# A change to a kernel

A Trainium2 kernel in raw Bass. Each change is traced through the code before it is run; then its result is given, and at the end why.

## The inputs

The reference program's inputs, by name, type and shape:

~~~text
x: float32 [2, 1024, 256]
ctx_1024: float32 [2, 77, 256]
L0_attn_g1: float32 [256]
L0_attn_Wq: float32 [1024, 256]
L0_attn_Wkv: float32 [128, 256]
L0_attn_Wout: float32 [256, 1024]
L0_attn_g2: float32 [256]
L0_xattn_W_q: float32 [256, 256]
L0_xattn_b_q: float32 [256]
L0_xattn_W_k: float32 [256, 256]
L0_xattn_b_k: float32 [256]
L0_xattn_W_v: float32 [256, 256]
L0_xattn_b_v: float32 [256]
L0_xattn_W_out: float32 [256, 256]
L0_xattn_b_out: float32 [256]
L0_ffn_w_router: float32 [256, 4]
L0_ffn_w_v: float32 [4, 256, 2048]
L0_ffn_w_proj: float32 [4, 1024, 256]
~~~

## The kernel

This version passes the check below. Parts that the changes do not touch are left out, as marked.

~~~python
from contextlib import ExitStack
import concourse.bass as bass
from concourse import mybir
F32 = mybir.dt.float32
F32R = mybir.dt.float32r
I32 = mybir.dt.int32
ACT = mybir.ActivationFunctionType
ALU = mybir.AluOpType
AX = mybir.AxisListType
P = 128
BATCH, SEQ, DIM = 2, 1024, 256
TOKENS = BATCH * SEQ
TILES = TOKENS // P
TPB = SEQ // P
CH = DIM // P
HEADS, DH = 16, 64
GROUPS = 4
HPG = HEADS // GROUPS
QKV = HEADS * DH + 2 * DH
NQ = 3
QB = QKV // NQ
HPB = QB // DH
CTX, CPAD = 77, 80
XH, XD = 16, 16
HK = XH * CPAD
HKC = HK // P
SB = 4 * CPAD
EXP, HID = 4, 1024
SORTED = TOKENS // P + EXP - 1
ROW = DIM + 1
EPS = 1e-5
SIM_SCALE = 16.0
NEG = -1e30
RING = 4
KV = TPB + 2
XS = 4
WB = 3
STAGES = [
    ("xattn_out", 0, -3, 0.00), ("heads_out", 3, -1, 0.02), ("z2_turn", 0, -2, 0.04),
    ("q_turn", 0, 1, 0.06), ("q_turn", 1, 1, 0.09), ("out_turn", 0, -1, 0.12), ("out_turn", 1, -1, 0.14),
    ("x2_logits", 0, -3, 0.15), ("q_turn", 2, 1, 0.17), ("norm_x", 0, 2, 0.19),
    ("q_turn", 3, 1, 0.21), ("q_turn", 4, 1, 0.23),
    ("heads_out", 0, 0, 0.26), ("out_proj", 0, -1, 0.27), ("z_turn", 0, 2, 0.30),
    ("scores", 0, -2, 0.33), ("scores", 1, -2, 0.37), ("xa_norm", 0, -1, 0.39),
    ("scores", 2, -2, 0.41), ("scores", 3, -2, 0.45),
    ("qkv", 0, 2, 0.48), ("x1_stats", 0, -1, 0.50), ("heads_out", 1, 0, 0.51), ("qkv", 1, 2, 0.53),
    ("probs_exp", 0, -2, 0.55), ("qkv", 2, 2, 0.57), ("z2_norm", 0, -1, 0.59), ("qkv_squares", 0, 2, 0.61),
    ("probs_sum", 0, -2, 0.63), ("qkv_sums", 0, 2, 0.66), ("probs_norm", 0, -2, 0.69),
    ("heads_out", 2, 0, 0.76), ("q_norm", 0, 2, 0.80), ("probs_turn", 0, -2, 0.83),
    ("q_high", 0, 2, 0.86), ("probs_turn", 1, -2, 0.88), ("q_low", 0, 2, 0.92), ("probs_turn", 2, -2, 0.94),
]
READER = {
    "z_turn": ["act"], "qkv": ["act"] * 3, "q_turn": ["act", "dve", "act", "dve", "act"],
    "heads_out": ["dve"] * 4, "out_turn": ["act"] * 2, "out_proj": ["dve"], "z2_turn": ["act"],
    "scores": ["dve"] * 4, "probs_turn": ["act", "dve", "act"], "xattn_out": ["dve"],
}
LN = 4
AHEAD = 3
LATER = {"pe": 0, "dve": 2, "act": 3, "pool": 3}
IDLE_POSITIONS = 8
FIRST_SLOT, LAST_SLOT = -2, TILES - 1 + 3
def plan_steps():
    steps, start = [], []
    for t in range(TILES):
        for g in range(GROUPS):
            start.append(len(steps))
            steps += [(t, g, j) for j in range(t % TPB + 1)]
    start.append(len(steps))
    return steps, start
def plan_side(start, freed):
    positions, side = [], []
    counts = {e: sum(1 for q, _ in freed if q == e) for e in ("act", "dve")}
    for slot in range(FIRST_SLOT, LAST_SLOT + 1):
        if 0 <= slot < TILES:
            ks = list(range(start[GROUPS * slot], start[GROUPS * (slot + 1)]))
        else:
            ks = [None] * IDLE_POSITIONS
        here = [[] for _ in ks]
        for name, part, shift, at in sorted(STAGES, key=lambda s: s[3]):
            t = slot + shift
            if not 0 <= t < TILES:
                continue
            job = None
            if name in READER:
                e = READER[name][part]
                counts[e] += 1
                job = len(freed)
                freed.append((e, counts[e]))
            here[int(at * len(ks))].append((name, part, t, job))
        positions += ks
        side += here
    return positions, side
def build(nc, x, wqkv_t, wout_t, g1, g2, ctx_t, xwq, xwk_t, xwv_t, xwout_t, biases, xbout,
          wr_t, w_v, w_proj, out):
    steps, group_start = plan_steps()
    N_STEPS = len(steps)
    setup = [("kv", m) for m in range(4)]
    for b in range(BATCH):
        setup += [("g", b, c, n) for c in range(CH) for n in range(4)]
        setup += [("bias", b, n) for n in range(4)]
        setup += [("v", b, n) for n in range(HKC)]
    freed = []
    for s in setup:
        e = "dve" if s[0] == "kv" else "act"
        freed.append((e, 1 + sum(1 for q, _ in freed if q == e)))
    positions, side = plan_side(group_start, freed)
    group_end = {group_start[n + 1] - 1: n for n in range(len(group_start) - 1)}
    job_of = {(name, part, t): job for here in side for name, part, t, job in here}
    N_SIDE = len(freed)
    x_rows = x.rearrange("(t p) d -> p t d", p=P)
    with ExitStack() as keep:
        def sem(name):
            return keep.enter_context(nc.semaphore(name))
        def sb(ctx, name, shape, dt=F32):
            return ctx.enter_context(nc.sbuf_tensor(name, shape, dt))
        under = ExitStack()
        fz = sb(under, "fz", [P, DIM])
        fzh = sb(under, "fzh", [P, CH, P], F32R)
        fzl = sb(under, "fzl", [P, CH, P], F32R)
        gate = sb(under, "gate", [P, 2, HID])
        hT = sb(under, "hT", [P, HID // P, P])
        under.close()
        xall = sb(keep, "xall", [P, TILES, ROW])
        ident = sb(keep, "ident", [P, P])
        half = sb(keep, "half", [P, HEADS + 2])
        logits = sb(keep, "logits", [P, TILES, EXP])
        pos_i = sb(keep, "pos_i", [P, TILES], I32)
        expert_i = sb(keep, "expert_i", [P, SORTED + 1], I32)
        tri = sb(keep, "tri", [P, P])
        ones = sb(keep, "ones", [P, P])
        pad_row = sb(keep, "pad_row", [P, ROW])
        idnum = sb(keep, "idnum", [P, TILES], I32)
        early = ExitStack()
        wqkv = sb(early, "wqkv", [P, CH, QKV])
        wout = sb(early, "wout", [P, HEADS * DH // P, DIM])
        g1c = sb(early, "g1c", [P, CH])
        g2b = sb(early, "g2b", [P, DIM])
        boutb = sb(early, "boutb", [P, DIM])
        wrb = sb(early, "wrb", [P, EXP, DIM])
        G = [sb(early, f"G{b}", [P, CH, HK]) for b in range(BATCH)]
        BI = [sb(early, f"BI{b}", [P, HK], F32R) for b in range(BATCH)]
        VP = [sb(early, f"VP{b}", [P, HKC, DIM]) for b in range(BATCH)]
        pick = sb(early, "pick", [P, P], F32R)
        stat = sb(early, "stat", [P, TILES, 6])
        mv = sb(early, "mv", [P, TILES, 2])
        rin = sb(early, "rin", [P, TILES])
        rstd = sb(early, "rstd", [P, TILES])
        floor = sb(early, "floor", [P, HEADS + 2])
        rn = sb(early, "rn", [P, HEADS + 2])
        temp = ExitStack()
# ... lines 151 to 157 left out
        kvT = sb(temp, "kvT", [P, 4, BATCH, CPAD])
        own = sb(temp, "own", [P, 8, CPAD])
        kbd = sb(temp, "kbd", [P, CH, 8, CPAD])
        vbd = sb(temp, "vbd", [P, CH, 8, CPAD])
# ... lines 162 to 230 left out
        S = [keep.enter_context(nc.psum_tensor(f"S{n}", [P, 512], F32)) for n in range(AHEAD)]
        O = [keep.enter_context(nc.psum_tensor(f"O{n}", [P, 512], F32)) for n in range(2)]
        W = [keep.enter_context(nc.psum_tensor(f"W{n}", [P, 512], F32)) for n in range(WB)]
        HT = [W[2], S[2]]
        sorted_rows = nc.dram_tensor("sorted_rows", [SORTED * P, ROW], F32, kind="Internal").ap()
# ... lines 236 to 320 left out
        def freed_wait(eng, job):
            if job >= WB:
                who, n = freed[job - WB]
                eng.wait_ge(act_freed if who == "act" else dve_freed, n)
        def store(pool, n):
            pool.wait_ge(res_ready, n + 1)
            pool.indirect_dma_start(out=out, out_offset=bass.IndirectOffsetOnAxis(
                ap=xs[:, n % XS, DIM:ROW].bitcast(I32), axis=0), in_=res[:, n % 2, :], in_offset=None,
                bounds_check=TOKENS - 1, oob_is_err=False).then_inc(stored[n % 2], 16)
        def program(engine):
            for n in range(len(positions) + LATER[engine]):
                k = positions[n] if n < len(positions) else None
                m = n - LATER[engine]
                yield k, side[m] if m >= 0 else []
        def freed_count(name, part, t):
            return freed[job_of[name, part, t]][1]
        def job_count(name, part, t):
            return job_of[name, part, t] + 1
        @block.sync
        def _(sp):
            for b in range(BATCH):
                sp.dma_start(xall[:, b * TPB:(b + 1) * TPB, 0:DIM], x_rows[:, b * TPB:(b + 1) * TPB, :])\
                    .then_inc(x_in[b], 16)
            sp.dma_start(wk[:], xwk_t.rearrange("(c p) n -> p c n", p=P)).then_inc(wk_in, 16)
            sp.dma_start(wv[:], xwv_t.rearrange("(c p) n -> p c n", p=P)).then_inc(wk_in, 16)
            sp.dma_start(ctxs[:], ctx_t.rearrange("(c p) n -> p c n", p=P)).then_inc(wk_in, 16)
            sp.dma_start(bcol[:], biases).then_inc(wk_in, 16)
            sp.dma_start(wq2[:], xwq.rearrange("(c p) n -> p c n", p=P)).then_inc(wk_in, 16)
            sp.dma_start(wo2[:], xwout_t.rearrange("(c p) n -> p c n", p=P)).then_inc(wk_in, 16)
            sp.dma_start(wout[:], wout_t.rearrange("(c p) n -> p c n", p=P)).then_inc(wo_in, 16)
            sp.wait_ge(consts, 14)
            for n in range(SORTED):
                sp.dma_start(sorted_rows[n * P:(n + 1) * P, :], pad_row[:]).then_inc(pad_out, 16)
            sp.wait_ge(logit_ready, TILES)
            sp.wait_ge(act_done, 1)
            sp.wait_ge(pe_done, 1)
            for n in range(EXP * CH):
                e, c = n // CH, n % CH
                if n >= 2:
                    sp.wait_ge(wlo_ready, n - 1)
                sp.dma_start(raw[:, n % 2, :], w_v[e, c * P:(c + 1) * P, :]).then_inc(raw_in[n % 2], 16)
                if c == 0:
                    sp.dma_start(wps[:, e], w_proj[e].rearrange("(c p) n -> p c n", p=P)).then_inc(ffn_w, 16)
            sp.wait_ge(scattered, 16 * TILES)
            for n in range(SORTED):
                if n >= XS:
                    sp.wait_ge(stored[(n - XS) % 2], 16 * ((n - XS) // 2 + 1))
                sp.dma_start(xs[:, n % XS, :], sorted_rows[n * P:(n + 1) * P, :]).then_inc(xs_in[n % XS], 16)
        @block.gpsimd
        def _(pool):
            nc.gpsimd.memset(ident[:], 0.0).then_inc(consts, 1)
            nc.gpsimd.memset(tri[:], 1.0).then_inc(consts, 1)
            nc.gpsimd.memset(own[:], 1.0).then_inc(consts, 1)
            nc.gpsimd.memset(rowm[:], 0.0).then_inc(consts, 1)
            nc.gpsimd.memset(half[:], -0.5).then_inc(consts, 1)
# ... lines 376 to 381 left out
            nc.gpsimd.affine_select(out=tri[:], in_=tri[:], compare_op=ALU.is_gt, fill=0.0, base=0,
                                    pattern=[[1, P]], channel_multiplier=-1).then_inc(consts, 1)
            nc.gpsimd.affine_select(out=own[:], in_=own[:], compare_op=ALU.is_ge, fill=0.0, base=0,
                                    pattern=[[-XD, 8], [0, CPAD]], channel_multiplier=1).then_inc(own_ok, 1)
            for n in range(2):
                nc.gpsimd.affine_select(out=rowm[:, n:n + 1], in_=rowm[:, n:n + 1], compare_op=ALU.not_equal,
                                        fill=1.0, base=-n, pattern=[[0, 1]], channel_multiplier=1).then_inc(consts, 1)
            pool.wait_ge(own_ok, 1)
            nc.gpsimd.affine_select(out=own[:], in_=own[:], compare_op=ALU.is_ge, fill=0.0, base=XD - 1,
                                    pattern=[[XD, 8], [0, CPAD]], channel_multiplier=-1).then_inc(own_ok, 1)
            nc.gpsimd.iota(xall[:, :, DIM:ROW].bitcast(I32), pattern=[[P, TILES], [0, 1]], base=0,
# ... lines 393 to 399 left out
            pool.wait_ge(rows_in, 48)
            nc.gpsimd.partition_broadcast(g2b[:], g2b[0:1, :]).then_inc(spread, 1)
            nc.gpsimd.partition_broadcast(boutb[:], boutb[0:1, :]).then_inc(spread, 1)
            nc.gpsimd.partition_broadcast(wrb[:].rearrange("p e n -> p (e n)"),
                                          wrb[0:1].rearrange("p e n -> p (e n)")).then_inc(spread, 1)
            pool.wait_ge(stats_in, 1)
            nc.gpsimd.tensor_tensor(rstd[:], rin[:], half[:, 0:TILES], ALU.pow).then_inc(rstd_ok, 1)
            n_root = 0
            def root():
                nonlocal n_root
                n_root += 1
                pool.wait_ge(ln_step, n_root)
                if n_root > LN:
                    pool.wait_ge(ln_step, n_root)
                nc.gpsimd.tensor_tensor(rs2[:, n_root % LN, :], ri2[:, n_root % LN, :], half[:, 0:1], ALU.pow).then_inc(ln_root, 1)
            for k, stages in program("pool"):
                if k is not None and steps[k][2] == steps[k][0] % TPB:
                    pool.wait_ge(p_ready, k + 1)
                    blk = pr[:, k % RING, :].rearrange("p (h q) -> p h q", h=HPG)
                    nc.gpsimd.affine_select(out=blk, in_=blk, compare_op=ALU.is_ge, fill=0.0, base=0,
                                            pattern=[[0, HPG], [1, P]], channel_multiplier=-1).then_inc(masked, 1)
                for name, part, t, job in stages:
                    if name == "qkv_sums":
                        pool.wait_ge(ssc_ready, t + 1)
                        if t >= 1:
                            pool.wait_ge(qn_ready, t)
                        nc.gpsimd.tensor_tensor(rn[:, 0:HEADS + 1], ssc[:, 0:HEADS + 1], half[:, 0:HEADS + 1],
                                                ALU.pow).then_inc(rn_ready, 1)
                    elif name == "q_low":
                        pool.wait_ge(qhi_ready, t + 1)
                        pool.wait_ge(qlo_ready, t + 1)
                        if t >= KV:
                            pool.wait_ge(pv_done, group_start[GROUPS * TPB * ((t - KV) // TPB + 1)])
                        vs = t % KV
                        nc.gpsimd.tensor_copy(vhi[:, vs, 0:DH], qhl[:, HEADS + 1, 0, :].bitcast(F32)).then_inc(v_ready, 1)
                        nc.gpsimd.tensor_copy(vlo[:, vs, 0:DH], qhl[:, HEADS + 1, 1, :].bitcast(F32)).then_inc(v_ready, 1)
                    elif name == "out_proj":
                        root()
                    elif name == "xa_norm":
                        pool.wait_ge(xa_ready, t + 1)
                        nc.gpsimd.tensor_tensor(xa[:], xa[:], g2b[:], ALU.mult).then_inc(xa_step, 1)
                        pool.wait_ge(xa_step, t + 1)
                        nc.gpsimd.tensor_tensor(xall[:, t, 0:DIM], xall[:, t, 0:DIM], xa[:], ALU.add)\
                            .then_inc(x1_ready, 1)
                    elif name == "x1_stats":
                        root()
                    elif name == "z2_norm":
                        pool.wait_ge(z2_ready, t + 1)
                        nc.gpsimd.tensor_tensor(xall[:, t, 0:DIM], xall[:, t, 0:DIM], boutb[:], ALU.add)\
                            .then_inc(x1b_ready, 1)
                    elif name == "probs_norm":
                        pool.wait_ge(rsm_ready, t + 1)
                        nc.gpsimd.tensor_tensor(sc[:], sc[:], rsm[:].unsqueeze(2).broadcast_to([P, XH, CPAD]),
                                                ALU.mult).then_inc(pn_ready, 1)
                    elif name == "xattn_out":
                        root()
            pool.wait_ge(pad_out, 16 * SORTED)
            pool.wait_ge(x2_ready, TILES)
            pool.wait_ge(logit_ready, TILES)
            nc.gpsimd.iota(tnum_i[:], pattern=[[1, SORTED + 1]], base=0, channel_multiplier=0).then_inc(tile_num, 1)
            pool.wait_ge(pos_ready, 1)
            for t in range(TILES):
                pool.indirect_dma_start(out=sorted_rows, out_offset=bass.IndirectOffsetOnAxis(ap=pos_i[:, t:t + 1], axis=0),
                                        in_=xall[:, t, :], in_offset=None).then_inc(scattered, 16)
            for n in range(SORTED):
                pool.wait_ge(f_step, n + 1)
                nc.gpsimd.tensor_tensor(frs[:], fri[:], half[:, 0:1], ALU.pow).then_inc(f_root, 1)
                if n >= 2:
                    store(pool, n - 2)
            store(pool, SORTED - 2)
            store(pool, SORTED - 1)
            for n in range(2):
                pool.wait_ge(stored[n], 16 * ((SORTED - n + 1) // 2))
        @block.scalar
        def _(act):
            carried = set()
            def carry_off(G_):
                if G_ in carried or (G_ == len(group_start) - 2 and False):
                    return
                carried.add(G_)
                act.wait_ge(pv_done, group_start[G_ + 1])
                if G_ >= 2:
                    act.wait_ge(rl_ready, G_ - 1)
                nc.scalar.copy(oT[0:DH + 1, G_ % 2, :], O[G_ % 2][0:DH + 1, :]).then_inc(ot_ready, 1)
            act.dma_start(wqkv[:], wqkv_t.rearrange("(c p) n -> p c n", p=P)).then_inc(w_in, 16)
            act.dma_start(g1c[:], g1).then_inc(w_in, 16)
            for job, s in enumerate(setup):
                if s[0] == "kv":
                    continue
                act.wait_ge(side_ready, job + 1)
                w = W[job % WB]
                if s[0] == "g":
                    _, b, c, n = s
                    nc.scalar.copy(G[b][:, c, n * SB:(n + 1) * SB], w[:, 0:SB]).then_inc(act_freed, 1)
                elif s[0] == "bias":
                    _, b, n = s
                    if b > 0 and n == 0:
                        act.wait_ge(bias_step, 5 * b)
                    nc.scalar.copy(braw[:, n * SB:(n + 1) * SB], w[:, 0:SB]).then_inc(act_freed, 1)
                else:
                    _, b, n = s
                    nc.scalar.copy(VP[b][:, n, :], w[:, 0:DIM]).then_inc(act_freed, 1)
            seen_last = False
            for k, stages in program("act"):
                seen_last = seen_last or k == N_STEPS - 1
                if k is not None:
                    act.wait_ge(s_ready, k + 1)
                    if k >= RING:
                        act.wait_ge(pl_ready, k - RING + 1)
                    nc.scalar.activation(pr[:, k % RING, :], S[k % AHEAD][:], ACT.Exp, scale=SIM_SCALE)\
                        .then_inc(p_ready, 1)
                    if k - AHEAD in group_end:
                        carry_off(group_end[k - AHEAD])
                for name, part, t, job in stages:
                    if name == "z_turn":
                        act.wait_ge(side_ready, job + 1)
                        if t >= 1:
                            act.wait_ge(side_ready, job_count("qkv", 2, t - 1))
                        nc.scalar.copy(zT[:].rearrange("p c n -> p (c n)"), W[job % WB][:, 0:DIM]).then_inc(act_freed, 1)
                    elif name == "qkv":
                        act.wait_ge(side_ready, job + 1)
                        if t >= 1 and part == 0:
                            act.wait_ge(qn_ready, t)
                            act.wait_ge(sq_ready, t)
                        nc.scalar.copy(qraw[:, part * QB:(part + 1) * QB], W[job % WB][:, 0:QB]).then_inc(act_freed, 1)
                    elif name == "qkv_squares":
                        act.wait_ge(act_freed, freed_count("qkv", 2, t))
                        if t >= 1:
                            act.wait_ge(ss_ready, t)
                        nc.scalar.activation(sq[:], qraw[:], ACT.Square).then_inc(sq_ready, 1)
                    elif name == "q_high":
                        act.wait_ge(qn_ready, t + 1)
                        if t >= 1:
                            act.wait_ge(side_ready, job_count("q_turn", 4, t - 1))
                            act.wait_ge(v_ready, 2 * t)
                            act.wait_ge(kdup_ready, 2 * t)
                        nc.scalar.copy(qhl[:, :, 0, :], qn[:]).then_inc(qhi_ready, 1)
                    elif name == "q_turn" and part in (0, 2):
                        act.wait_ge(side_ready, job + 1)
                        if t >= 2:
                            act.wait_ge(s_ready, group_start[GROUPS * (t - 1)])
                        nc.scalar.copy(qT[t % 2][:, 4 * part:4 * part + 4, :].rearrange("p h q -> p (h q)"),
                                       W[job % WB][:]).then_inc(act_freed, 1)
                    elif name == "q_turn" and part == 4:
                        act.wait_ge(side_ready, job + 1)
                        if t >= KV:
                            act.wait_ge(s_ready, group_start[GROUPS * TPB * ((t - KV) // TPB + 1)])
                        nc.scalar.copy(kT[:, t % KV].rearrange("p a k -> p (a k)"), W[job % WB][:, 0:2 * P])\
                            .then_inc(act_freed, 1)
                    elif name == "out_turn":
                        act.wait_ge(side_ready, job + 1)
                        if t >= 1 and part == 0:
                            act.wait_ge(side_ready, job_count("out_proj", 0, t - 1))
                        nc.scalar.copy(onT[:, 4 * part:4 * part + 4, :].rearrange("p c q -> p (c q)"), W[job % WB][:])\
                            .then_inc(act_freed, 1)
                    elif name == "z2_turn":
                        act.wait_ge(side_ready, job + 1)
                        if t >= 1:
                            act.wait_ge(side_ready, job_count("scores", 3, t - 1))
                        nc.scalar.copy(z2T[:].rearrange("p c n -> p (c n)"), W[job % WB][:, 0:DIM]).then_inc(act_freed, 1)
                    elif name == "probs_exp":
                        act.wait_ge(sc_ready, t + 1)
                        nc.scalar.activation(sc[:], sc[:], ACT.Exp).then_inc(pe_ready, 1)
                    elif name == "probs_turn" and part != 1:
                        act.wait_ge(side_ready, job + 1)
                        if t >= 1 and part == 0:
                            act.wait_ge(side_ready, job_count("xattn_out", 0, t - 1))
                        c = min(4, HKC - 4 * part)
                        nc.scalar.copy(pT[:, 4 * part:4 * part + c, :].rearrange("p c q -> p (c q)"),
                                       W[job % WB][:, 0:c * P]).then_inc(act_freed, 1)
                if k is None and seen_last:
                    for e in sorted(group_end):
                        if e > N_STEPS - 1 - AHEAD and group_end[e] not in carried:
                            carry_off(group_end[e])
            act.wait_ge(act_freed, max(n for e, n in freed if e == "act"))
            act.wait_ge(pe_ready, TILES)
            act.wait_ge(qhi_ready, TILES)
            act.sem_inc(act_done, 1)
            for n in range(EXP * CH):
                act.wait_ge(raw_in[n % 2], 16 * (n // 2 + 1))
                nc.scalar.copy(whi[:, n // CH, n % CH, :], raw[:, n % 2, :]).then_inc(whi_ready, 1)
            def rows_high(n):
                act.wait_ge(f_turn, n + 1)
                if n >= 1:
                    act.wait_ge(up_ready, 2 * n)
                nc.scalar.copy(fzh[:].rearrange("p c n -> p (c n)"), W[0][:, 0:DIM]).then_inc(fzh_ready, 1)
            def hidden_out(n):
                for c in range(2):
                    act.wait_ge(h_turned, 2 * n + c + 1)
                    if n >= 1 and c == 0:
                        act.wait_ge(down_ready, n)
                    nc.scalar.copy(hT[:, 4 * c:4 * c + 4, :].rearrange("p c q -> p (c q)"), HT[c][:]).then_inc(hT_ready, 1)
            rows_high(0)
            for n in range(SORTED):
                act.wait_ge(up_ready, 2 * n + 1)
                if n >= 2:
                    act.wait_ge(h_turned, 2 * (n - 1))
                for c in range(2):
                    nc.scalar.activation(gate[:, n % 2, c * 512:(c + 1) * 512], S[c][:], ACT.Silu).then_inc(gate_ready, 1)
                if n + 1 < SORTED:
                    rows_high(n + 1)
                if n >= 1:
                    hidden_out(n - 1)
            hidden_out(SORTED - 1)
        @block.vector
        def _(dve):
            n_ln = 0
            n_used = 0
            n_self = 0
            def own_step(ins):
                nonlocal n_self
                n_self += 1
                ins.then_inc(ln_self, 1)
                dve.wait_ge(ln_self, n_self)
            def root_of(src):
                nonlocal n_ln
                n_ln += 1
                n = n_ln % LN
                own_step(nc.vector.bn_stats(st2[:], src))
                own_step(nc.vector.bn_aggr(mv2[:, n, :], st2[:]))
                if n_ln > LN:
                    dve.wait_ge(ln_root, n_ln - LN)
                nc.vector.tensor_scalar(ri2[:, n, :], mv2[:, n, 1:2], EPS, None, ALU.add).then_inc(ln_step, 1)
            def normed(out_, src):
                nonlocal n_used
                n_used += 1
                dve.wait_ge(ln_root, n_used)
                return nc.vector.tensor_scalar(out_, src, mv2[:, n_used % LN, 0:1], rs2[:, n_used % LN, :],
                                               ALU.subtract, ALU.mult)
            nc.vector.memset(floor[:, 0:HEADS], 3.90625e-27).then_inc(dconst, 1)
            nc.vector.memset(floor[:, HEADS:HEADS + 2], 1e-24).then_inc(dconst, 1)
            nc.vector.memset(rn[:], 1.0).then_inc(dconst, 1)
            nc.vector.memset(kvT[:], 0.0).then_inc(dconst, 1)
            nc.vector.memset(braw[:], 0.0).then_inc(dconst, 1)
            dve.wait_ge(dconst, 5)
            for t in range(TILES):
                dve.wait_ge(x_in[t // TPB], 16)
                nc.vector.bn_stats(stat[:, t, :], xall[:, t, 0:DIM]).then_inc(stats_ok, 1)
            for t in range(TILES):
                dve.wait_ge(stats_ok, t + 1)
                nc.vector.bn_aggr(mv[:, t, :], stat[:, t, :]).then_inc(stats_ok, 1)
            dve.wait_ge(stats_ok, 2 * TILES)
            nc.vector.tensor_scalar(rin[:], mv[:, :, 1], 1.0 + EPS, EPS * EPS, ALU.mult, ALU.add).then_inc(stats_in, 1)
            dve.wait_ge(w_in, 32)
            for c in range(CH):
                nc.vector.tensor_scalar(wqkv[:, c, :], wqkv[:, c, :], g1c[:, c:c + 1], None, ALU.mult).then_inc(wq_scaled, 1)
            dve.wait_ge(wk_in, 16 * 6)
            for m in range(CH):
                nc.vector.tensor_copy(bqb[:, m, :], bcol[:, 0, m:m + 1].broadcast_to([P, P])).then_inc(bd_ready, 1)
            for m in range(4):
                dve.wait_ge(side_ready, m + 1)
                src = W[m % WB][:, 0:BATCH * CTX].rearrange("p (b k) -> p b k", b=BATCH)
                nc.vector.tensor_scalar(kvT[:, m, :, 0:CTX], src, bcol[:, 1 + m // CH, m % CH:m % CH + 1],
                                        0.25 if m < CH else 1.0, ALU.add, ALU.mult).then_inc(dve_freed, 1)
            dve.wait_ge(dve_freed, 4)
            dve.wait_ge(own_ok, 2)
            dve.wait_ge(consts, 14)
            for b in range(BATCH):
                if b > 0:
                    dve.wait_ge(side_ready, 4 + 22 * b)
                for m in range(CH):
                    for dst, src in ((kbd, m), (vbd, CH + m)):
                        nc.vector.tensor_tensor(dst[:, m], own[:], kvT[:, src, b, :].unsqueeze(1).broadcast_to([P, 8, CPAD]),
                                                ALU.mult).then_inc(bd_ready, 1)
                dve.wait_ge(act_freed, 22 * b + 12)
# ... lines 665 to 670 left out
                dve.wait_ge(bias_step, 5 * b + 3)
                nc.vector.tensor_scalar(blo[:], blo[:], rowm[:, 1:2], None, ALU.mult).then_inc(bias_step, 1)
                dve.wait_ge(bias_step, 5 * b + 4)
                nc.vector.scalar_tensor_tensor(out=BI[b][:], in0=bhi[:].bitcast(F32), scalar=rowm[:, 0:1], in1=blo[:],
                                               op0=ALU.mult, op1=ALU.add).then_inc(bias_step, 1)
            nc.vector.tensor_scalar(pick[:], ones[:], rowm[:, 0:1], rowm[:, 1:2], ALU.mult, ALU.add).then_inc(bias_step, 1)
            dve.wait_ge(bias_step, 5 * BATCH + 1)
            dve.wait_ge(side_ready, len(setup))
            dve.wait_ge(act_freed, len(setup) - 4)
            nc.vector.memset(vhi[:, :, DH:DH + 2].bitcast(F32), 1.0).then_inc(dconst, 1)
            nc.vector.memset(vlo[:, :, DH:DH + 2].bitcast(F32), 0.0).then_inc(dconst, 1)
            dve.wait_ge(rstd_ok, 1)
            diag = 0
            for k, stages in program("dve"):
                if k is not None:
                    t, _, j = steps[k]
                    if j == t % TPB:
# ... lines 688 to 695 left out
                    nc.vector.tensor_tensor(pl[:, k % RING, :], pr[:, k % RING, :], ph[:, k % RING, :].bitcast(F32),
                                            ALU.subtract).then_inc(pl_ready, 1)
                for name, part, t, job in stages:
                    if name == "norm_x":
                        if t >= 2:
# ... lines 701 to 703 left out
                    elif name == "qkv_sums":
                        dve.wait_ge(sq_ready, t + 1)
                        if t >= 1:
                            dve.wait_ge(ssc_ready, t)
                        nc.vector.tensor_reduce(ss[:], sq[:].rearrange("p (h d) -> p h d", d=DH), AX.X, ALU.add)\
                            .then_inc(ss_ready, 1)
                        dve.wait_ge(ss_ready, t + 1)
                        if t >= 1:
                            dve.wait_ge(rn_ready, t)
                        nc.vector.tensor_tensor(ssc[:], ss[:], floor[:], ALU.max).then_inc(ssc_ready, 1)
                    elif name == "q_norm":
                        dve.wait_ge(rn_ready, t + 1)
# ... lines 716 to 721 left out
                    elif name == "q_low":
# ... lines 723 to 726 left out
                        for n in range(2):
                            nc.vector.tensor_copy(kdup[:, n], qhl[:, HEADS, n, :].bitcast(F32).unsqueeze(1).broadcast_to([P, 2, DH]))\
                                .then_inc(kdup_ready, 1)
                    elif name == "q_turn" and part in (1, 3):
                        dve.wait_ge(side_ready, job + 1)
                        if t >= 2:
                            dve.wait_ge(s_ready, group_start[GROUPS * (t - 1)])
                        nc.vector.tensor_copy(qT[t % 2][:, 4 * part:4 * part + 4, :].rearrange("p h q -> p (h q)"),
                                              W[job % WB][:]).then_inc(dve_freed, 1)
                    elif name == "probs_turn" and part == 1:
                        dve.wait_ge(side_ready, job + 1)
                        nc.vector.tensor_copy(pT[:, 4:8, :].rearrange("p c q -> p (c q)"), W[job % WB][:]).then_inc(dve_freed, 1)
                    elif name == "heads_out":
                        dve.wait_ge(side_ready, job + 1)
                        src = W[job % WB][:, 0:HPG * (DH + 1)].rearrange("p (h d) -> p h d", d=DH + 1)
                        nc.vector.reciprocal(rl[:], src[:, :, DH]).then_inc(rl_ready, 1)
                        dve.wait_ge(rl_ready, GROUPS * t + part + 1)
                        if t >= 2 and part == 0:
                            dve.wait_ge(side_ready, job_count("out_turn", 1, t - 2))
                        nc.vector.tensor_tensor(
# ... lines 747 to 767 left out
                    elif name == "scores":
                        dve.wait_ge(side_ready, job + 1)
                        if t >= 1 and part == 0:
                            dve.wait_ge(side_ready, job_count("probs_turn", 2, t - 1))
                        src = W[job % WB][:, 0:SB].rearrange("p (h k) -> p h k", k=CPAD)
                        nc.vector.tensor_reduce(mx[:, 4 * part:4 * part + 4], src, AX.X, ALU.max).then_inc(mx_ready, 1)
                        dve.wait_ge(mx_ready, 4 * t + part + 1)
                        nc.vector.tensor_tensor(sc[:, 4 * part:4 * part + 4, :], src,
# ... lines 776 to 780 left out
                    elif name == "probs_sum":
                        dve.wait_ge(pe_ready, t + 1)
                        nc.vector.tensor_reduce(sm[:], sc[:], AX.X, ALU.add).then_inc(sm_ready, 1)
                        dve.wait_ge(sm_ready, t + 1)
                        if t >= 1:
                            dve.wait_ge(pn_ready, t)
                        nc.vector.reciprocal(rsm[:], sm[:]).then_inc(rsm_ready, 1)
                    elif name == "xattn_out":
                        dve.wait_ge(side_ready, job + 1)
                        dve.wait_ge(x1b_ready, t + 1)
                        nc.vector.tensor_tensor(xall[:, t, 0:DIM], xall[:, t, 0:DIM], W[job % WB][:, 0:DIM], ALU.add)\
                            .then_inc(dve_freed, 1)
                        dve.wait_ge(dve_freed, freed[job][1])
                        dve.sem_inc(x2_ready, 1)
                        root_of(xall[:, t, 0:DIM])
                    elif name == "x2_logits":
                        normed(z3[:], xall[:, t, 0:DIM]).then_inc(z3_ready, 1)
                        dve.wait_ge(z3_ready, t + 1)
                        for e in range(EXP):
                            last = nc.vector.tensor_tensor_reduce(junk[:], z3[:], wrb[:, e, :], 1.0, 0.0, ALU.mult, ALU.add,
                                                                  logits[:, t, e:e + 1])
                            own_step(last)
                        dve.sem_inc(logit_ready, 1)
            n_r = 0
            def r(ins):
                nonlocal n_r
                n_r += 1
                ins.then_inc(route, 1)
                dve.wait_ge(route, n_r)
            dve.wait_ge(act_done, 1)
            dve.wait_ge(pe_done, 1)
            r(nc.vector.tensor_reduce(best[:], logits[:], AX.X, ALU.max))
            r(nc.vector.tensor_tensor(eq[:], logits[:], best[:].unsqueeze(2).broadcast_to([P, TILES, EXP]), ALU.is_equal))
            r(nc.vector.memset(left[:], 1.0))
# ... lines 815 to 818 left out
            N_OH = n_r
# ... lines 820 to 823 left out
            for t in range(TILES):
                r(nc.vector.tensor_tensor(base[:, t + 1, :], base[:, t, :], tot[:, t, :], ALU.add))
            r(nc.vector.tensor_scalar(cnt_i[:], base[:, TILES, :], float(P - 1), None, ALU.add))
            r(nc.vector.tensor_scalar(cnt_s[:], cnt_i[:], 7, None, ALU.arith_shift_right))
            r(nc.vector.tensor_copy(cnt_f[:], cnt_s[:]))
            r(nc.vector.memset(end[:, 0:1], 0.0))
            for e in range(EXP):
                r(nc.vector.tensor_tensor(end[:, e + 1:e + 2], end[:, e:e + 1], cnt_f[:, e:e + 1], ALU.add))
            r(nc.vector.tensor_scalar(off[:], end[:, 0:EXP], float(P), None, ALU.mult))
            r(nc.vector.tensor_tensor(rank[:], base[:, 0:TILES, :], W[0][:, 0:TILES * EXP].rearrange("p (t e) -> p t e", e=EXP), ALU.add))
            r(nc.vector.tensor_tensor(rank[:], rank[:], off[:].unsqueeze(1).broadcast_to([P, TILES, EXP]), ALU.add))
            r(nc.vector.tensor_tensor(rank[:], rank[:], oh[:], ALU.mult))
            r(nc.vector.tensor_reduce(posf[:], rank[:], AX.X, ALU.add))
            nc.vector.tensor_copy(pos_i[:], posf[:]).then_inc(pos_ready, 1)
            dve.wait_ge(tile_num, 1)
            r(nc.vector.tensor_copy(tnum[:], tnum_i[:]))
            r(nc.vector.tensor_scalar(ecmp[:], tnum[:], end[:, 1:2], None, ALU.is_ge))
            for e in range(1, EXP - 1):
                r(nc.vector.scalar_tensor_tensor(out=ecmp[:], in0=tnum[:], scalar=end[:, e + 1:e + 2], in1=ecmp[:],
                                                 op0=ALU.is_ge, op1=ALU.add))
            r(nc.vector.tensor_copy(expert_i[:], ecmp[:]))
            assert n_r == ROUTE_STEPS
            n_f = 0
            def f(ins):
                nonlocal n_f
                n_f += 1
                ins.then_inc(f_self, 1)
                dve.wait_ge(f_self, n_f)
# ... lines 852 to 855 left out
            def norm_rows(n):
                src = xs[:, n % XS, 0:DIM]
                dve.wait_ge(xs_in[n % XS], 16 * (n // XS + 1))
                f(nc.vector.bn_stats(fst[:], src))
                f(nc.vector.bn_aggr(fmv[:], fst[:]))
                nc.vector.tensor_scalar(fri[:], fmv[:, 1:2], EPS, None, ALU.add).then_inc(f_step, 1)
                dve.wait_ge(f_root, n + 1)
                if n >= 1:
                    dve.wait_ge(f_turn, n)
                nc.vector.tensor_scalar(fz[:], src, fmv[:, 0:1], frs[:], ALU.subtract, ALU.mult).then_inc(fz_ready, 1)
            def rows_low(n):
                dve.wait_ge(fzh_ready, n + 1)
                nc.vector.tensor_tensor(fzl[:].rearrange("p c n -> p (c n)"), W[0][:, 0:DIM],
                                        fzh[:].rearrange("p c n -> p (c n)").bitcast(F32), ALU.subtract)\
                    .then_inc(fzT_ready, 1)
            def add_rows(n):
                dve.wait_ge(down_ready, n + 1)
                if n >= 2:
                    dve.wait_ge(stored[n % 2], 16 * (n // 2))
                nc.vector.tensor_tensor(res[:, n % 2, :], xs[:, n % XS, 0:DIM], W[1][:, 0:DIM], ALU.add)\
                    .then_inc(res_ready, 1)
            norm_rows(0)
# ... lines 878 to 892 left out
        def _(pe):
            pe.wait_ge(wk_in, 16 * 6)
            pe.wait_ge(consts, 14)
            for job, s in enumerate(setup):
                freed_wait(pe, job)
                w = W[job % WB]
# ... lines 899 to 925 left out
            def scores_of(k):
                t, g, j = steps[k]
                if k >= AHEAD:
                    pe.wait_ge(p_ready, k - AHEAD + 1)
                if g == 0 and j == 0:
                    pe.wait_ge(act_freed, freed_count("q_turn", 4, t))
                    pe.wait_ge(dve_freed, freed_count("q_turn", 3, t))
                ks = (t - t % TPB + j) % KV
                q = qT[t % 2][:, HPG * g:HPG * (g + 1), :].rearrange("p h q -> p (h q)")
                nc.tensor.matmul(S[k % AHEAD][:], kT[:, ks, 0, :], q, start=True, stop=False)
                nc.tensor.matmul(S[k % AHEAD][:], kT[:, ks, 1, :], q, start=False, stop=True).then_inc(s_ready, 1)
            def values_of(k):
                t, g, j = steps[k]
                G_ = GROUPS * t + g
                o = O[G_ % 2][0:DH + 1, :]
                if j == 0:
                    if G_ >= 2:
                        pe.wait_ge(ot_ready, G_ - 1)
                    if g == 0:
                        pe.wait_ge(v_ready, 2 * (t + 1))
                vs = (t - t % TPB + j) % KV
                last = j == t % TPB
                pe.wait_ge(ph_ready, k + 1)
                nc.tensor.matmul(o, vhi[:, vs, 0:DH + 1], ph[:, k % RING, :], start=j == 0, stop=False)
                nc.tensor.matmul(o, vlo[:, vs, 0:DH + 1], ph[:, k % RING, :], start=False, stop=False)
                pe.wait_ge(pl_ready, k + 1)
                nc.tensor.matmul(o, vhi[:, vs, 0:DH + 1], pl[:, k % RING, :], start=False, stop=last).then_inc(pv_done, 1)
            for k, stages in program("pe"):
                if k == 0:
                    for n in range(AHEAD):
                        scores_of(n)
                if k is not None:
                    values_of(k)
                    if k + AHEAD < N_STEPS:
                        scores_of(k + AHEAD)
                for name, part, t, job in stages:
                    b = t // TPB
                    if name == "z_turn":
# ... lines 964 to 984 left out
                    elif name == "heads_out":
                        pe.wait_ge(ot_ready, GROUPS * t + part + 1)
                        freed_wait(pe, job)
                        for h in range(HPG):
                            mm = nc.tensor.transpose(W[job % WB][:, h * (DH + 1):(h + 1) * (DH + 1)],
                                                     oT[0:DH + 1, (GROUPS * t + part) % 2, h * P:(h + 1) * P],
                                                     ident[0:DH + 1, 0:DH + 1])
                        mm.then_inc(side_ready, 1)
# ... lines 993 to 1011 left out
                    elif name == "scores":
                        pe.wait_ge(act_freed, freed_count("z2_turn", 0, t))
                        freed_wait(pe, job)
                        w = W[job % WB][:, 0:SB]
                        nc.tensor.matmul(w, pick[:], BI[b][:, part * SB:(part + 1) * SB], start=True, stop=False)
                        for c in range(CH):
                            mm = nc.tensor.matmul(w, z2T[:, c, :], G[b][:, c, part * SB:(part + 1) * SB],
                                                  start=False, stop=c == CH - 1)
                        mm.then_inc(side_ready, 1)
                    elif name == "probs_turn":
# ... lines 1022 to 1044 left out
            def turn_rows(n):
                pe.wait_ge(fz_ready, n + 1)
                if n >= 1:
                    pe.wait_ge(fzT_ready, n)
                for c in range(CH):
                    mm = nc.tensor.transpose(W[0][:, c * P:(c + 1) * P], fz[:, c * P:(c + 1) * P], ident[:])
                mm.then_inc(f_turn, 1)
            def up(n):
# ... lines 1053 to 1056 left out
                for part, banks in ((0, S[0:2]), (1, O)):
                    for q in range(2):
                        if n >= 1:
                            pe.wait_ge(gate_ready if part == 0 else h_ready, 2 * (n - 1) + q + 1)
                        for m, (rows, w, c) in enumerate(passes):
                            at = expert * (CH * 2 * HID) + (c * 2 * HID + part * HID + q * 512)
                            mm = nc.tensor.matmul(banks[q][:], rows[:, c, :], w[:, bass.ds(at, 512)],
                                                  start=m == 0, stop=m == len(passes) - 1)
                    mm.then_inc(up_ready, 1)
                return expert
            def turn_hidden(n):
                pe.wait_ge(h_ready, 2 * n + 2)
                for q in range(2):
                    if n >= 1:
                        pe.wait_ge(hT_ready, 2 * (n - 1) + q + 1)
                    for c in range(4):
                        mm = nc.tensor.transpose(HT[q][:, c * P:(c + 1) * P],
                                                 gate[:, n % 2, (4 * q + c) * P:(4 * q + c + 1) * P], ident[:])
                    mm.then_inc(h_turned, 1)
            def down(n, expert):
                if n >= 1:
                    pe.wait_ge(res_ready, n)
                flat = wps[:].rearrange("p e c n -> p (e c n)")
                for c in range(HID // P):
                    if c % 4 == 0:
                        pe.wait_ge(hT_ready, 2 * n + c // 4 + 1)
                    at = expert * (HID // P * DIM) + c * DIM
                    mm = nc.tensor.matmul(W[1][:, 0:DIM], hT[:, c, :], flat[:, bass.ds(at, DIM)],
                                          start=c == 0, stop=c == HID // P - 1)
                mm.then_inc(down_ready, 1)
            turn_rows(0)
            before = None
            for n in range(SORTED):
                expert = up(n)
# ... lines 1091 to 1098 left out
ONEHOT_STEPS = 10
ROUTE_STEPS = 46
def kernel(**inputs):
# ... lines 1102 to 1122 left out
    }
    nc = bacc.Bacc("TRN2", target_bir_lowering=False, num_devices=1)
    args, feed = {}, {}
    for name, a in arrays.items():
        a = np.ascontiguousarray(a)
        feed[f"in_{name}"] = a
        args[name] = nc.dram_tensor(f"in_{name}", a.shape, mybir.dt.from_np(a.dtype), kind="ExternalInput").ap()
    out = nc.dram_tensor("out_0", (TOKENS, DIM), F32, kind="ExternalOutput").ap()
    build(nc, out=out, **args)
    r = run_bass_kernel_spmd(nc, [feed], core_ids=[0])
    return r.results[0]["out_0"].reshape(BATCH, SEQ, DIM)
~~~

## The check

Each version is built for the chip and then run in the instruction-level simulator with its race detector on. The run must end, and the outputs must be finite and agree with the reference within bounds. A version can fail by a data race, a semaphore race, a deadlock, NaN or inf, wrong values, a read of memory that it has not written, or a refusal by the build. The simulator fills memory that was never written with NaN and refuses most reads of bytes that still belong to an earlier tile.

## Change 1, to the kernel above

~~~diff
--- before.py
+++ after.py
@@ -58,6 +58,7 @@
 AHEAD = 3
 LATER = {"pe": 0, "dve": 2, "act": 3, "pool": 3}
 IDLE_POSITIONS = 8
+MIN_POSITIONS = 12
 FIRST_SLOT, LAST_SLOT = -2, TILES - 1 + 3
 def plan_steps():
     steps, start = [], []
@@ -72,7 +73,10 @@
     counts = {e: sum(1 for q, _ in freed if q == e) for e in ("act", "dve")}
     for slot in range(FIRST_SLOT, LAST_SLOT + 1):
         if 0 <= slot < TILES:
-            ks = list(range(start[GROUPS * slot], start[GROUPS * (slot + 1)]))
+            own = range(start[GROUPS * slot], start[GROUPS * (slot + 1)])
+            ks = []
+            for n, k in enumerate(own):
+                ks += [k] + [None] * (max(len(own), MIN_POSITIONS) * (n + 1) // len(own) - len(ks) - 1)
         else:
             ks = [None] * IDLE_POSITIONS
         here = [[] for _ in ks]
~~~

### Trace

1. The diff, in order.
 - Hunk 1 adds the constant `MIN_POSITIONS = 12`.
 - Hunk 2 replaces the list `ks` of a real slot by the same steps with `None` entries spread between them. It touches `positions`, the index `int(at * len(ks))` of most stages in a padded slot, and so the instruction order of PE, ACT, DVE and Pool. No buffer, bank, shape or semaphore is added. `own` is local to `plan_side`, so it does not clash with the SBUF tensor `own` in `build`.

2. The padding arithmetic. A tile has 4·(t%8+1) steps.
 - t=0: len 4. At n=0, 12·1//4−0−1 = 2 `None`s follow, and the later steps repeat this. Steps 0, 1, 2, 3 sit at positions 0, 3, 6, 9 of 12.
 - t=1: len 8, ends 1, 3, 4, 6, 7, 9, 10, 12. Steps sit at 0, 1, 3, 4, 6, 7, 9, 10.
 - t=2 and up: len ≥ 12, so there is no `None`. Tiles 8 and 9 repeat 0 and 1. Counts are never negative, and all steps stay in order.

3. Does an inner `None` trigger the tail of ACT early? `if k is None and seen_last` needs k == N_STEPS−1 to have passed. Tile 15 has 32 steps and no padding, so only the trailing idle slots meet it. Closed.

4. Does `scores_of` still find its queries? Tile 1's first score step is k=4, issued when PE handles k=1 at position 3. It waits for `freed_count("q_turn", 4, t)`. That stage is at int(0.23·12) = 2 in slot 0, earlier on PE. ACT drains side[2] at its position 5, after exp of k=0 and k=1, whose scores were issued in PE's prologue. DVE drains q_turn 3 (int(0.21·12) = 2) at position 4, also after k=1. No cycle here.

5. Does `heads_out` still find its transposed source? For tile 0, part 0, shift 0, it is at int(0.26·12) = 3. PE reaches it after `values_of(1)` and `scores_of(4)`, and runs `pe.wait_ge(ot_ready, GROUPS * t + part + 1)`, that is ot_ready ≥ 1.
 - The only producer is `carry_off(0)` on ACT. `if k - AHEAD in group_end: carry_off(group_end[k - AHEAD])` reaches group 0 (ending at step 0) only at k=3. The other call site is the tail of step 3.
 - k=3 is now ACT position 9 of slot 0.

6. What must ACT pass before position 9? `program("act")` lags by 3, so position p carries side[p−3]. Positions 3 to 8 drain side[0] to side[5].
 - At position 6, k=2: the exp needs s_ready 3 from the prologue, and k−AHEAD = −1 is no group end. Then side[3] is drained.
 - side[3] of slot 0 holds, by order of `at`, heads_out 0 (0.26, t=0) and z_turn (0.30·12 = 3.6, so 3; t=2).
 - For z_turn ACT runs `act.wait_ge(side_ready, job + 1)`. Job numbers follow the sorted order, so z_turn's job is one above heads_out's.

7. Who raises side_ready that far? PE, one increment per job in job order: heads_out ends in `mm.then_inc(side_ready, 1)`, and z_turn comes after it in the same side[3] list. The z_turn body on PE is left out, but the stage loop cannot reach it before heads_out returns.
 - PE holds at heads_out for ot_ready 1, with side_ready equal to that job's index.
 - ACT holds at position 6 for two more than that, and cannot reach k=3 at position 9.
 - Neither has another source: ot_ready is incremented in `carry_off`, on ACT's own later instruction. This is a closed cycle, whatever the timing.

8. Was this cycle absent before? With 4 positions heads_out 0 was at int(1.04) = 1, and ACT met k=3 at position 3, where exp and `carry_off(0)` precede the drain of side[0]. The unpadded order needed no PE side job of slot 0 first, so the heads_out wait was met. Padding moved step k+3 nine positions away while the lag stays 3 positions.

9. Remaining places. Step 4's premise holds: PE gets past position 3's `scores_of(4)`, so the stop is at heads_out unless something earlier stops it. Slot 8 has the same spacing as slot 0 and would meet the same cycle. The left-out DVE lines could only add waits, not supply ot_ready early. A wrong value would need execution beyond slot 0.

10. Forecast: a deadlock in slot 0 between PE's ot_ready wait in heads_out 0 and ACT's side_ready wait in z_turn(2). It is fixed by program order on both queues, so it comes before any value is produced.

Verdict before the run: it deadlocks (chance of passing: 3 in 100).

### Result

The version deadlocked.

~~~text
DeadlockException: Deadlock detected!
simulate(): machine quiescent with 14 timeline(s) still parked — deadlock:
  Core 0: PE waits for ACT, ACT waits for PE.
  Core 0: PE is stuck at I-6977 (EventSemaphore, just before kernel.py:993): ot_ready (Sem136) is 0 and must be >= 1. ACT I-1007 (TensorCopy, kernel.py:487) would add 1, but comes 5 instructions after I-998, where ACT is stuck; 63 more instructions would add to it.
  Core 0: ACT is stuck at I-998 (EventSemaphore, just before kernel.py:522): side_ready (Sem110) is 66 and must be >= 68. PE I-6981 (Matmult, kernel.py:993
~~~

## Trying a fix

Steps 5 to 7 found this. PE's wait at line 993 is `heads_out` for tile 0 (ot_ready 0, needs 1); ACT's at line 522 is `z_turn` (side_ready 66, needs 68). The printed message is cut. A repair must issue `carry_off` on ACT in side order, before later stages.

~~~diff
--- before.py
+++ after.py
@@ -516,5 +516,7 @@
                         carry_off(group_end[k - AHEAD])
                 for name, part, t, job in stages:
-                    if name == "z_turn":
+                    if name == "heads_out":
+                        carry_off(GROUPS * t + part)
+                    elif name == "z_turn":
                         act.wait_ge(side_ready, job + 1)
                         if t >= 1:
~~~

ACT now carries group 0 before `z_turn`, needing only pv_done 1, which PE raises at position 0. Parts 1 to 3 and slot 8 are served alike. Both triggers go in group order and `carried` stops a second copy, so ot_ready counts hold. Each padded group ends on PE before its `heads_out`. The left-out stage bodies could still hide a second wait that depends on step spacing; the printed waits show none. Chance of passing: 88 in 100.

The patched version passed the check.

The run confirms the cycle is gone under the check; the patched version was not run on a chip. It cures the fault and keeps the padding. In slot 0 PE's `heads_out` 0 waits until ACT drains side[3] at position 6, though `carry_off(0)` could be issued earlier. "must issue `carry_off` on ACT in side order" overstates: in slot 0 any place on ACT after the exp of step 0, which `pv_done` 1 needs, and before the `z_turn` wait serves.

## Why change 1 failed

The rule, from the code and matched by the message: ACT must issue the copy that raises `ot_ready` before any ACT wait on a PE job queued behind `heads_out`.

In the kernel before the change a step was a position inside a real slot, so `k - AHEAD` and the stage lag counted the same three places, and the copy came ahead of the stage list.

A chip would hang too (not run): the debugging page of the Trainium skill lists an unsatisfiable set of semaphore waits as a cause of hangs.

The trace in hindsight. The forecast was right, and by the real cause. Steps 5 to 7 decided it, and the patched version, which only adds a `carry_off` call at `heads_out`, bears them out.

Step 10 is false in "before any value is produced": 66 PE side jobs, the setup included, had completed, and ACT had passed its exps of steps 0, 1 and 2. What is true is that no row of `out` had been stored.

Step 7 did not need the left-out PE body of `z_turn`: the message names as the next source a PE Matmult at kernel.py:993, the very line that PE is stuck just before. Step 9's statement that the left-out DVE lines do not supply `ot_ready` holds too: the message counts one copy plus 63 more, as many as the 64 groups that ACT carries. Step 9 is inexact on slot 8. A cycle over `ot_ready` closes there too, but already in side[0]: PE holds at `heads_out` 3 of tile 7, whose `carry_off(31)` comes only at ACT's position 6, and ACT holds at position 3 in `z2_turn` of tile 6, a job queued behind it. The failing run stopped before that slot, and the patched version passes through it.

To carry over. When empty positions are inserted into a software-pipelined schedule, check every offset counted in steps against those counted in positions. Here, for group 0, `k - AHEAD` stretched from three positions to nine while the stage lag stayed at three.
